# A change to a kernel

A Trainium2 kernel in raw Bass. Each change is traced through the code before it is run; then its result is given, and at the end why.

## The inputs

The reference program's inputs, by name, type and shape:

~~~text
x: float32 [2, 1024, 256]
ctx_1024: float32 [2, 64, 256]
L0_attn_W_in: float32 [256, 64]
L0_attn_b_in: float32 [64]
L0_attn_W_gate: float32 [256, 256]
L0_attn_b_gate: float32 [256]
L0_attn_W_out: float32 [256, 256]
L0_attn_b_out: float32 [256]
L0_attn_A: float32 [64, 64]
L0_attn_Bm: float32 [64, 64]
L0_attn_C: float32 [256, 64]
L0_attn_D: float32 [256, 64]
L0_xattn_Wq: float32 [256, 256]
L0_xattn_bq: float32 [256]
L0_xattn_Wk: float32 [256, 256]
L0_xattn_bk: float32 [256]
L0_xattn_Wv: float32 [256, 256]
L0_xattn_bv: float32 [256]
L0_xattn_Wo: float32 [256, 256]
L0_xattn_bo: float32 [256]
L0_ffn_Wr: float32 [256, 8]
L0_ffn_br: float32 [8]
L0_ffn_W_up: float32 [4, 256, 682]
L0_ffn_b_up: float32 [4, 682]
L0_ffn_W_down: float32 [8, 682, 256]
L0_ffn_b_down: float32 [8, 256]
~~~

## The kernel

This version passes the check below. Parts that the changes do not touch are left out, as marked.

~~~python
from contextlib import ExitStack
import concourse.bass as bass
from concourse import mybir
def decoder_block(
    nc, x, ctx, w_in, b_in, w_gate, b_gate, w_out, b_out, a_mat, b_mat, c_mat, d_mat,
    wq, bq, wk, bk, wv, bv, wo, bo, wr, br, w_up, b_up, w_down, b_down, out,
):
    F32, F32R, BF16 = mybir.dt.float32, mybir.dt.float32r, mybir.dt.bfloat16
    F16 = mybir.dt.float16
    I32, U32 = mybir.dt.int32, mybir.dt.uint32
    I16 = mybir.dt.int16
    ALU, ACT, AX = mybir.AluOpType, mybir.ActivationFunctionType, mybir.AxisListType
    B, T, D = x.shape
    P = 128
    KC = D // P
    TOK = B * T
    L = 8
    CH = T // L
    NT = TOK // P
# ... lines 20 to 22 left out
    NS = w_in.shape[1]
# ... lines 24 to 26 left out
    PR = HD // 2
    E = wr.shape[1]
    TOP = TOK // E
# ... lines 30 to 32 left out
    FC = -(-F // P)
# ... lines 34 to 36 left out
    RW = D + E
    EPS = 1e-5
# ... lines 39 to 55 left out
    with es:
# ... lines 57 to 61 left out
        def place(name, shape, dt, at=None):
            size = 2 if dt in (BF16, F16, I16) else 4
            for s in shape[1:]:
                size *= s
            size = -(-size // 32) * 32
            if at is None:
                at = top[0]
                top[0] += size
            assert at + size <= 229344, (name, at + size)
            t = nc.alloc_sbuf_tensor_at(name, shape, dt, offset=at)
            offset_of[name] = at
            end_of[name] = at + size
            return t
        offset_of, end_of = {}, {}
        ident = place("ident", [P, P], F32)
# ... lines 77 to 90 left out
        half_mask = place("half_mask", [P, 2], F32)
# ... lines 92 to 106 left out
        warm = place("warm", [P, 1], F32)
# ... lines 108 to 123 left out
        bn6 = place("bn6", [P, 3 * NT, 6], F32)
        mean_var = place("mean_var", [P, 3 * NT, 2], F32)
        var_eps = place("var_eps", [P, 3 * NT], F32)
        neg_half = place("neg_half", [P, 4], F32)
        rstd = place("rstd", [P, 3 * NT], F32)
        shift = place("shift", [P, 3 * NT], F32)
        lgt = place("lgt", [P, NT, E], F32)
        X = place("X", [P, NT, RW], F32)
# ... lines 132 to 175 left out
        stage = [offset_of["QS"]]
# ... lines 177 to 200 left out
        FTH = place("FTH", [P, 4, KC, TOP], F32R, offset_of["X"])
        FTL = place("FTL", [P, 4, KC, TOP], F32R, end_of["FTH"])
        MH = place("MH", [P, 4, FC, TOP], F32R)
        ML = place("ML", [P, 4, FC, TOP], F32R)
        OHH = place("OHH", [P, PAIRS, NT, 16, PAIR], F16, offset_of["MH"] + 2 * FC * TOP * 4)
        OHL = place("OHL", [P, PAIRS, NT, 16, PAIR], F16, end_of["OHH"])
        OHT = place("OHT", [P, PAIRS, NT, 16, PAIR], F16, end_of["OHL"])
        token_b = place("token_b", [P, NT, PR_ROWS], F16, offset_of["MH"] + FC * TOP * 4)
        assert end_of["OHT"] <= end_of["MH"]
        WUR = place("WUR", [P, 2, KC, FP], F32)
# ... lines 211 to 216 left out
        Y = place("Y", [P, NT, D], F32)
        ROWS = [place("ROWS0", [P, TOK], F32R, offset_of["WUR"]), place("ROWS1", [P, TOK], F32R)]
        row_id = place("row_id", [P, TOK], I32, offset_of["Y"])
        own_row = place("own_row", [P, 2], F32)
        OUTH = place("OUTH", [P, 2, D], F32R, end_of["ROWS0"])
# ... lines 222 to 229 stand in the diff
        LV = place("LV", [P, P], F32)
        left = place("left", [P, 2, P], F32)
        junk = place("junk", [P, 2, P], BF16)
        junk_a = place("junk_a", [P, P], BF16)
# ... lines 234 to 251 left out
        bank = [es.enter_context(nc.psum_tensor(f"bank{k}", [P, 512], F32)) for k in range(8)]
# ... lines 253 to 256 left out
        def sem(name):
            return es.enter_context(nc.semaphore(name))
# ... lines 259 to 269 left out
        for g in UNITS:
            for which, stage in ((1, "z1"), (2, "z2")):
                if live(g, stage):
                    norm_order.append((which, g - LAG[stage]))
        norm_order += [(3, t) for t in range(NT)]
        norm_at = {what: k for k, what in enumerate(norm_order)}
        turn_of, uses = {}, [0] * 8
        def product(name, k):
            turn_of[name] = (k, uses[k])
            uses[k] += 1
# ... lines 280 to 377 left out
        for e in range(E):
            expert_steps.append(("up", e, 0))
            if e:
                expert_steps.append(("dn", e - 1))
            if 0 < e < E - 1:
                expert_steps.append(("gt", e + 1))
            expert_steps.append(("up", e, 1))
            if e == 0:
                expert_steps.append(("gt", 1))
# ... lines 387 to 392 stand in the diff
            if step == ("gt", 0):
                product("first_rows", 3)
            if step[0] == "gt":
                product(step, 5 + step[1] % 2)
            if step[0] == "dn":
# ... lines 398 to 404 stand in the diff
            k, u = turn_of[name]
            eng.wait_ge(filled[k], u + 1)
        def wait_moved(eng, name):
            k, u = turn_of[name]
            eng.wait_ge(moved[k], u + 1)
# ... lines 410 to 419 left out
        def added(t):
            q, i = divmod(t, 2)
            return Y[:, t, :] if q < BY_PE else bank_of(("sum", q))[:, i * D:(i + 1) * D]
# ... lines 423 to 435 left out
        km_made = sem("km_made")
        kf_made, kh_made, kl_made, ks_in, sel_made, vb_made, vb_init = [
            sem(n) for n in ("kf_made", "kh_made", "kl_made", "ks_in", "sel_made", "vb_made", "vb_init")]
# ... lines 439 to 444 stand in the diff
        q_hi, qs_in = sem("q_hi"), [sem("qs_in0"), sem("qs_in1")]
        bo_added = sem("bo_added")
        rec_made = sem("rec_made")
# ... lines 448 to 470 left out
        outh_made = sem("outh_made")
        dve_step, act_step, pool_step = sem("dve_step"), sem("act_step"), sem("pool_step")
        def chain(eng, s):
            count = [0]
            def link(ins):
                count[0] += 1
                ins.then_inc(s, 1)
                eng.wait_ge(s, count[0])
# ... lines 479 to 483 left out
        def _(sp):
            xr = by_tiles(x.rearrange("b t d -> (b t) d"))
            for n in range(NB):
# ... lines 487 to 489 left out
                sp.dma_start(X[:, TPB * n:TPB * (n + 1), 0:D], xr[:, b, j0:j0 + TPB, :]).then_inc(x_in[n], 16)
# ... lines 491 to 576 left out
            for b in range(B):
                sp.dma_start(by_tiles(summed)[:, b], X[:, NT // B * b:NT // B * (b + 1), 0:D]).then_inc(summed_out, 16)
            sp.wait_ge(routed_made, 1)
            for b in range(B):
                sp.dma_start(by_tiles(routed)[:, b], X[:, NT // B * b:NT // B * (b + 1), :]).then_inc(routed_out, 16)
# ... lines 582 to 586 left out
            load_down(E - 1)
            for e in range(E - 1):
                sp.wait_ge(scattered[e], 32)
            ys = summed.rearrange("(p i) d -> p i d", p=P)
# ... lines 591 to 602 stand in the diff
            sp.wait_ge(routed_out, 16 * B)
        @block.gpsimd
        def _(pool):
            link = chain(pool, pool_step)
# ... lines 607 to 609 left out
            link(pool.memset(ident[:], 0.0))
            pool.affine_select(out=ident[:], in_=ident[:], compare_op=ALU.not_equal, fill=1.0,
# ... lines 612 to 614 left out
            pool.tensor_copy(mx_s[NS:P, NS:P], ident[NS:P, NS:P]).then_inc(mx_made, 1)
# ... lines 616 to 619 left out
            link(pool.memset(neg_half[:], -0.5))
# ... lines 621 to 623 left out
            for j, f in enumerate((-1.0, -1.0, -1.0, -2.0, -1.0, 2.25, 0.0, 0.0)):
# ... lines 625 to 648 left out
            for k, row in enumerate((FR, 2 * FR, 3 * FR, 3 * FR + 1)):
# ... lines 650 to 666 left out
            for c in range(KC):
                wait_moved(pool, ("kt", c))
                for b in range(B):
                    pool.tensor_tensor(
                        KM[:, b, c], kt_s[:, c, b * SE:(b + 1) * SE].unsqueeze(1).to_broadcast([P, HD // KC, SE]),
                        mask_hi3[:].unsqueeze(2).to_broadcast([P, HD // KC, SE]), ALU.mult).then_inc(km_made, 1)
# ... lines 673 to 675 left out
            pool.tensor_tensor(kl_s[:], kf_s[:], kh_s[:].bitcast(F32), ALU.subtract).then_inc(kl_made, 1)
            pool.wait_ge(kl_made, 1)
            def scale(k, width=1, shifted=True):
                at = slice(k, k + width)
                pool.wait_ge(ln_var, k + width)
                link(pool.tensor_scalar(var_eps[:, at].unsqueeze(2), mean_var[:, at, 1:2], EPS, None, ALU.add))
                pool.tensor_tensor(rstd[:, at], var_eps[:, at], neg_half[:, 0:width], ALU.pow).then_inc(ln_pool, 1)
                scaled[0] += 1
                pool.wait_ge(ln_pool, scaled[0])
                if shifted:
                    pool.tensor_scalar(shift[:, k:k + 1], mean_var[:, k, 0:1], rstd[:, k:k + 1], -1.0,
                                       ALU.mult, ALU.mult).then_inc(ln_scale, 1)
            for g in UNITS:
# ... lines 689 to 691 left out
                if n is not None:
# ... lines 693 to 695 left out
                    xs = X[:, TPB * n:TPB * (n + 1), 0:D]
                    pool.tensor_tensor(xs, xs, bo_all[:].unsqueeze(1).to_broadcast([P, TPB, D]), ALU.add)\
                        .then_inc(bo_added, 1)
                if live(g, "z2"):
                    t = g - LAG["z2"]
                    k = norm_at[2, t]
                    scale(k, shifted=False)
                    if t < BY_POOL:
                        pool.tensor_scalar(X[:, t, 0:D], X[:, t, 0:D], mean_var[:, k, 0:1], rstd[:, k:k + 1],
                                           ALU.subtract, ALU.mult).then_inc(ln2_out, 1)
            phase2_over(pool)
            pool.memset(WUR[:, :, :, F + 2 * FR:FP], 0.0).then_inc(wu_zero, 1)
            def up_low(g):
                pool.wait_ge(wu_hi, g + 1)
                pool.tensor_tensor(WUL[:, g % 2], WUR[:, g % 2], WUH[:, g % 2].bitcast(F32), ALU.subtract)\
                    .then_inc(wu_lo_pool, 1)
            def down_low(e):
                pool.wait_ge(wd_hi, e + 1)
                if e >= 3:
                    wait_filled(pool, ("dn", e - 3, 1))
                last = WDR[:, e % 2, FC - 1]
                pool.tensor_scalar(last, last, stack_low[:, 1:2], None, ALU.mult).then_inc(wd_masked, 1)
                pool.tensor_tensor(WDL[:, e % 3, 0:FC - 1], WDR[:, e % 2, 0:FC - 1],
                                   WDH[:, e % 3, 0:FC - 1].bitcast(F32), ALU.subtract)
                pool.wait_ge(wd_masked, e + 1)
                pool.tensor_tensor(WDL[:, e % 3, FC - 1], last, WDH[:, e % 3, FC - 1].bitcast(F32), ALU.add)\
# ... lines 722 to 736 left out
            for e in range(E - 1):
                if e:
                    pool.wait_ge(scattered[e - 1], 32)
                for h in range(2):
                    wait_moved(pool, ("dn", e, h))
# ... lines 742 to 749 stand in the diff
            with nc.allow_non_contiguous_dma(reason="short bias columns"):
                act.wait_ge(win_zero, 1)
                act.dma_start(win_s[:, :, NS:P], w_in.rearrange("(c p) n -> p c n", p=P)).then_inc(win_in, 16)
                act.dma_start(ab_s[0:NS, :], a_mat).then_inc(ab_in, 16)
# ... lines 754 to 756 left out
            def whole(w, src, arrived):
                act.wait_ge(arrived, 16)
                act.activation(w[0][:], src[:], ACT.Copy).then_inc(w_hi, 1)
            whole(WIN, win_s, win_in)
            def x_high(n):
                for c in range(KC):
                    wait_filled(act, ("xt", n, c))
                    act.activation(XH[:, n, c], bank_of(("xt", n, c))[:], ACT.Copy).then_inc(xh_made, 1)
            x_high(0)
            for n in range(NB):
# ... lines 767 to 771 left out
                act.activation(HU[NS:P, n * BLK:(n + 1) * BLK], bank_of(("u", n))[NS:P, :], ACT.Identity,
                               bias=b_in_c[NS:P, :]).then_inc(sem_moved(("u", n)), 1)
                m = POWERS[n]
                wait_filled(act, ("tw", m))
                act.activation(TW[:, n + 1, :], bank[5][0:NS, 0:NS], ACT.Copy).then_inc(moved[5], 1)
# ... lines 777 to 779 left out
            def gate_out(g):
                n, c = g // 2, g % 2
                wait_filled(act, ("gate", g))
                act.activation(G[:, n, c], bank_of(("gate", g))[:], ACT.Sigmoid,
                               bias=b_gate_c[:, c:c + 1]).then_inc(sem_moved(("gate", g)), 1)
            for i in range(L):
                if POWER_AT.get(i, 256) < 256:
                    m = POWER_AT[i]
                    wait_filled(act, ("tw", m))
                    act.activation(TW[:, 4 + i, :], bank[5][0:NS, 0:NS], ACT.Copy).then_inc(moved[5], 1)
                if i == 0:
                    act.wait_ge(bias1_in, 16 * 3)
                if i == 1:
                    wait_filled(act, "cd")
                    act.activation(cdt_s[:], bank[0][:, 0:D], ACT.Copy).then_inc(moved[0], 1)
                    wait_filled(act, "ctx")
                    for c in range(KC):
                        got = bank[1][:, c * P:(c + 1) * P].rearrange("p (b s) -> p b s", b=B)
                        last = act.activation(ctd_s[:, c], got.unsqueeze(2).to_broadcast([P, B, 2, SE]), ACT.Copy)
                    last.then_inc(moved[1], 1)
                if i == 4:
                    wait_filled(act, "w1")
                    act.activation(W1[:], bank[3][:, 0:D], ACT.Copy).then_inc(moved[3], 1)
# ... lines 803 to 807 left out
            for k in range(len(LEVELS)):
# ... lines 809 to 811 left out
                if k in KT_AT:
                    c = KT_AT[k]
                    wait_filled(act, ("kt", c))
                    act.activation(kt_s[:, c], bank[c][:, 0:B * SE], ACT.Identity, bias=bk_c[:, c:c + 1])\
                        .then_inc(moved[c], 1)
                if k == 2:
# ... lines 818 to 820 left out
                    for h in range(2):
                        act.activation(kf_s[:, :, :, h, :], got, ACT.Copy, scale=half_mask[:, h:h + 1])\
                            .then_inc(kf_made, 1)
                if k == 3:
                    act.wait_ge(kf_made, 2)
                    act.activation(kh_s[:], kf_s[:], ACT.Copy).then_inc(kh_made, 1)
# ... lines 827 to 836 stand in the diff
                    act.wait_ge(km_made, 4)
                if j == 0 and m == 1:
                    wait_filled(act, ("q", 0, KC - 1))
                    wait_filled(act, ("q", 1, KC - 1))
# ... lines 841 to 843 left out
                act.activation(PT[m % 2][:, j, :], bank_of(("sc", m, j))[:], ACT.Exp, scale=SCALE)\
# ... lines 845 to 848 left out
            for g in UNITS:
                n = block_of(g, "x1t")
                if n is not None:
                    for c in range(KC):
# ... lines 853 to 856 left out
                        act.activation(X1[n][:, c], bank[c][:], ACT.Copy).then_inc(moved[c], 1)
                if live(g - 1, "z1"):
                    normalise(1, g - 1 - LAG["z1"])
                for q in GATE_UNITS.get(g, ()):
                    gate_out(q)
                for half in range(2):
# ... lines 863 to 865 left out
                    if half == 0 and block_of(g, "nmt") is not None:
# ... lines 867 to 874 left out
                        elif n >= 2:
                            wait_filled(act, ("sc", n - 2, 1))
                        act.activation(QS[KQ:P, n % 2, 0, :], bank[0][0:32, :], ACT.Copy).then_inc(qm_made, 1)
                        act.activation(NMT[0:32, n % 2, :], bank[0][0:32, :], ACT.Copy).then_inc(moved[0], 1)
                        wait_moved(act, ("nmt", n))
                        act.activation(QS[KQ:P, n % 2, 1, :], NMT[0:32, n % 2, :].bitcast(F32), ACT.Copy)\
                            .then_inc(qm_made, 1)
                for c in range(KC):
                    n = block_of(g - c, "q")
                    if n is not None:
# ... lines 885 to 888 left out
                        act.activation(QH[:, n % 2, c], bank_of(("q", n, c))[:], ACT.Identity,
                                       bias=bq_c[:, c:c + 1]).then_inc(q_hi, 1)
                if live(g, "att"):
# ... lines 892 to 895 left out
                    act.activation(ATH[:, t % 2], bank_of(("att", t))[:, 0:D], ACT.Copy).then_inc(ath_made, 1)
                n = batch_of(g, 0)
                if n is not None:
# ... lines 899 to 901 left out
                    act.activation(LGT[:], bank_of(("lg", n))[:, 0:P], ACT.Copy).then_inc(sem_moved(("lg", n)), 1)
# ... lines 903 to 914 left out
            act.activation(X[:, :, D:RW], S2[:], ACT.Copy).then_inc(routed_made, 1)
            def down_high(e, part=None):
                if part in (None, 0):
                    act.wait_ge(wd_in[e % 2], 80 * (e // 2 + 1))
                    if e >= 3:
                        wait_filled(act, ("dn", e - 3, 1))
# ... lines 921 to 923 left out
                if part in (None, 3):
                    act.activation(WDH[:, e % 3, FC - 1], WDR[:, e % 2, FC - 1], ACT.Identity,
                                   bias=stack_one[:, 1:2], scale=stack_sign[:, 1:2]).then_inc(wd_hi, 1)
            def up_high(g, part=None, half=None):
# ... lines 928 to 933 left out
                if part is None:
                    act.activation(WUH[:, g % 2], WUR[:, g % 2], ACT.Copy).then_inc(wu_hi, 1)
# ... lines 936 to 948 left out
            for r in range(ROUNDS):
# ... lines 950 to 954 left out
                with nc.allow_low_precision(reason="whole numbers up to 128"):
                    act.activation(junk_a[:], values, ACT.Sign, bias=back[:, r - 1:r] if r else first[:],
                                   accum_out=cnt[:, r, 2:3]).then_inc(cnt_act, 1)
# ... lines 958 to 962 left out
            act.activation(warm[:], half_mask[:, 0:1], ACT.Silu)
            def middle_high(e, p):
                o = bank_of(("up", e, p))
# ... lines 966 to 968 left out
                for i in range(2):
                    f = 2 * p + i
                    w = P if f < FC - 1 else 3 * FR
                    last = act.activation(mid[0:w, i], mid[0:w, i], ACT.Silu, bias=b_up_c[0:w, g, f:f + 1])
                last.then_inc(mid_made, 1)
                if e >= 4 and p == 0:
                    wait_filled(act, ("dn", e - 4, 1))
                act.wait_ge(mid_made, FPAIRS * e + p + 1)
                if p < FPAIRS - 1:
                    act.activation(MH[:, e % 4, 2 * p:2 * p + 2], mid, ACT.Copy).then_inc(mh_made, 1)
                else:
                    act.activation(MH[:, e % 4, FC - 2], mid[:, 0], ACT.Copy)
                    act.activation(MH[:, e % 4, FC - 1], mid[:, 1], ACT.Identity, bias=stack_one[:, 0:1],
                                   scale=stack_sign[:, 0:1]).then_inc(mh_made, 1)
            for step in expert_steps:
                e = step[1]
                if step[0] == "gt":
                    if e == 0:
                        wait_filled(act, "first_rows")
                        act.activation(FTH[:, 0, :, 0:P], bank_of("first_rows")[:, 0:TOP].rearrange("p (c n) -> p c n", c=KC),
                                       ACT.Copy).then_inc(fth_made, 1)
# ... lines 990 to 992 left out
                    got = bank_of(step)[:, :].rearrange("p (c n) -> p c n", c=KC)
                    at = slice(P if e == 0 else 0, TOP)
                    act.activation(FTH[:, e % 4, :, at], got[:, :, at], ACT.Copy).then_inc(fth_made, 1)
# ... lines 996 to 999 left out
                    if step[2] == 1 and e % GS == 0 and 2 <= e // GS + 1 < NG:
                        up_high(e // GS + 1)
            for h in range(2):
# ... lines 1003 to 1010 stand in the diff
            def turn(name):
                k, u = turn_of[name]
                assert order[k] == u, name
                order[k] += 1
                if u:
                    pe.wait_ge(moved[k], u)
                return bank[k]
# ... lines 1018 to 1026 left out
            def keep_busy(b, n):
                for _ in range(n):
                    pe.matmul(bank[b][:, :], ones_b[:], ones_b[:].unsqueeze(1).to_broadcast([P, 4, P]),
                              start=True, stop=True)
            ALLP = slice(None)
            def power(m):
                l = POWERS.index(m)
                o = turn(("pw", m))
# ... lines 1035 to 1042 left out
                if m < 256:
                    o = turn(("tw", m))
                    pe.matmul(o[0:NS, 0:NS], own, TW[:, l, :], start=True, stop=True).then_inc(filled[5], 1)
            def x_transposed(n):
                pe.wait_ge(x_in[n], 16)
                for c in range(KC):
                    o = turn(("xt", n, c))
                    for s in range(TPB):
                        last = pe.transpose(o[:, s * P:(s + 1) * P], X[:, TPB * n + s, c * P:(c + 1) * P], ident[:])
# ... lines 1052 to 1056 left out
            for n in range(NB):
                if n + 1 < NB:
                    x_transposed(n + 1)
                if n == 0:
                    pe.wait_ge(ab_in, 48)
                    o = turn("ab")
                    pe.transpose(o[0:NS, 0:P], ab_s[:, :], ident[:]).then_inc(filled[3], 1)
# ... lines 1064 to 1178 left out
            def transposed(n):
                pe.wait_ge(ln1_out, TPB * (n + 1))
# ... lines 1181 to 1265 left out
            def logits_transposed(n):
                o = turn(("lgt", n))
                wait_moved(pe, ("lg", n))
                pe.transpose(o[:, 0:P], LGT[:], ident[:]).then_inc(sem_filled(("lgt", n)), 1)
# ... lines 1270 to 1312 left out
            pe.transpose(o[:, 0:P], S2[:].rearrange("p t e -> p (t e)"), ident[:]).then_inc(filled[0], 1)
# ... lines 1314 to 1366 left out
            def tokens(e):
# ... lines 1368 to 1375 left out
                for c in range(KC):
                    for h in range(1 if e == 0 else 0, 2):
                        last = pe.transpose(o[:, (2 * c + h) * P:(2 * c + h + 1) * P],
                                            XG[:, 2 * e + h, c * P:(c + 1) * P], ident[:])
                last.then_inc(sem_filled(("gt", e)), 1)
            def up(e, p):
# ... lines 1382 to 1390 left out
                o = turn(("up", e, p))
                for i in range(2):
                    f = 2 * p + i
                    cols = slice(f * P, (f + 1) * P)
                    if (e, p, i) == (0, 0, 0):
                        for n, (w, x) in enumerate(((WUH, FTH), (WUL, FTH), (WUH, FTL))):
# ... lines 1397 to 1407 left out
            def down(e):
                pe.wait_ge(wd_hi, e + 1)
                wait_down_low(pe, e)
                for h, p in ((0, 0), (1, 0), (0, 1), (0, 2), (1, 1), (1, 2)):
                    o = turn(("dn", e, h)) if p == 0 else bank_of(("dn", e, h))
                    if h == 0:
                        wait_moved(pe, ("up", e, p))
                    cols = slice(h * P, (h + 1) * P)
                    for f in range(2 * p, 2 * p + 2):
                        if f < FC - 1:
                            for k, (a, b) in enumerate(((MH, WDH), (MH, WDL), (ML, WDH))):
# ... lines 1419 to 1423 left out
            for kind, *at in expert_steps:
                {"gt": tokens, "up": up, "dn": down}[kind](*at)
                if (kind, *at) == ("up", 0, 1):
                    slot_numbers(PAIRS - 1)
# ... lines 1428 to 1449 stand in the diff
            link = chain(dve, dve_step)
            def low(w, src, n):
                dve.wait_ge(w_hi, n)
                dve.tensor_tensor(w[1][:], src[:], w[0][:].bitcast(F32), ALU.subtract).then_inc(w_lo, 1)
            low(WIN, win_s, 1)
            def x_low(n):
                for c in range(KC):
                    dve.wait_ge(xh_made, KC * n + c + 1)
                    dve.tensor_tensor(XL[:, n, c], bank_of(("xt", n, c))[:], XH[:, n, c].bitcast(F32), ALU.subtract)\
                        .then_inc(sem_moved(("xt", n, c)), 1)
            def head_rows():
# ... lines 1461 to 1465 left out
                dve.tensor_scalar(half_mask[:, 0:1], pf[:, 0:1], 0.0, None, ALU.is_equal)
                dve.tensor_scalar(half_mask[:, 1:2], pf[:, 0:1], 1.0, None, ALU.is_equal)
# ... lines 1468 to 1486 left out
            def masks(part):
# ... lines 1488 to 1494 left out
                if part == 1:
                    dve.tensor_copy(pf[:, 2:6], pbits[:, 2:6])
                    link(dve.tensor_copy(ident_b[:], ident[:]))
# ... lines 1498 to 1523 left out
                if part == 9:
# ... lines 1525 to 1527 left out
                    dve.tensor_scalar(junk_m[:], col_f[:, 0:1], 0.0, None, ALU.mult).then_inc(masks_made, 1)
# ... lines 1529 to 1542 left out
            for k, d in enumerate(LEVELS):
# ... lines 1544 to 1552 left out
                if k in V_AT:
# ... lines 1554 to 1557 left out
                    got, bias = [w.rearrange("p (j h d) -> p j h d", j=PR, h=2) for w in (bank[4 + b][:, 0:D], bv_all[:])]
# ... lines 1559 to 1564 left out
            for q in range(4):
# ... lines 1566 to 1570 left out
                dve.tensor_tensor(to, to, got, ALU.add).then_inc(sem_moved(name), 1)
# ... lines 1572 to 1579 left out
            def add(which, t, name):
                if t % TPB == 0:
                    dve.wait_ge(xb_added if which == 1 else bo_added, t // TPB + 1)
                wait_filled(dve, name)
                r = X[:, t, 0:D]
                dve.tensor_tensor(r, bank_of(name)[:, 0:D], r, ALU.add).then_inc(sem_moved(name), 1)
            def statistics(which, t, name):
                wait_moved(dve, name)
                k = norm_at[which, t]
                dve.bn_stats(bn6[:, k, :], X[:, t, 0:D]).then_inc(ln_stats, 1)
            def mean_variance(which, t):
                k = norm_at[which, t]
                dve.wait_ge(ln_stats, k + 1)
                dve.bn_aggr(mean_var[:, k, :], bn6[:, k, :]).then_inc(ln_var, 1)
# ... lines 1594 to 1623 left out
            def second_normalise(t):
                k = norm_at[2, t]
                dve.wait_ge(ln_pool, k + 1)
                dve.tensor_scalar(X[:, t, 0:D], X[:, t, 0:D], mean_var[:, k, 0:1], rstd[:, k:k + 1],
                                  ALU.subtract, ALU.mult).then_inc(ln2_out_dve, 1)
            def largest(part):
# ... lines 1630 to 1632 left out
                dve.tensor_tensor(lm[:, at], lgt[:, at], mxl[:, at].unsqueeze(2).to_broadcast([P, at.stop - at.start, E]),
                                  ALU.subtract).then_inc(lm_made, 1)
            def probabilities(part):
# ... lines 1636 to 1639 left out
                dve.tensor_tensor(S2[:, at], ex[:, at], rcp[:, at].unsqueeze(2).to_broadcast([P, at.stop - at.start, E]),
                                  ALU.mult).then_inc(s2_made, 1)
            def weighted_sums(t):
                return bank_of(("pv", t))[:, 0:34 * PR].rearrange("p (h d) -> p h d", d=DK + 1)
            def inverse_sums(t):
                wait_filled(dve, ("pv", t))
                dve.reciprocal(REC[:, t % 2, :].unsqueeze(2), weighted_sums(t)[:, :, DK:DK + 1]).then_inc(rec_made, 1)
# ... lines 1647 to 1724 left out
            def counts(r):
                values, moved_back = so_far(r)
                for j in range(2):
                    reached = step_table[:, r, 3 + j:4 + j].to_broadcast([P, P])
                    last = dve.scalar_tensor_tensor(junk[:, j, :], values, moved_back, reached, ALU.add, ALU.is_ge,
                                                    accum_out=cnt[:, r, j:j + 1])
# ... lines 1731 to 1738 left out
            for r in range(ROUNDS):
# ... lines 1740 to 1748 left out
                if r == 1:
                    wait_moved(dve, "st")
                    h = HIGH_ROUNDS
                    dve.tensor_scalar(low_bits, bits[:, 1], 3 * (STEP[h - 1] - STEP[h]) - (UNIT[h - 1] - UNIT[h]) / 2,
                                      None, ALU.add).then_inc(rest_made, 1)
# ... lines 1754 to 1756 left out
                if r == ROUNDS - 1:
                    dve.tensor_reduce(low_part[:], back[:, HIGH_ROUNDS:r], AX.X, ALU.add).then_inc(left_made, 1)
# ... lines 1759 to 1761 left out
                dve.scalar_tensor_tensor(junk_n[:], bank_of(name)[:, 0:3], TOP - 0.5, steps[:, r, 0:3], ALU.is_ge,
                                         ALU.mult, accum_out=back[:, r:r + 1]).then_inc(sem_moved(name), 1)
# ... lines 1764 to 1775 left out
            dve.tensor_tensor(eq[:], ge[:], gt[:], ALU.subtract).then_inc(equal_in, 1)
            dve.tensor_tensor_scan(flat(cig), flat(reset_g), flat(gt), 0.0, ALU.mult, ALU.add).then_inc(above_in, 1)
            dve.wait_ge(equal_in, 1)
            dve.tensor_tensor_scan(flat(cie), flat(reset_e), flat(eq), 0.0, ALU.mult, ALU.add).then_inc(equal_in, 1)
            wait_filled(dve, "pg")
            dve.tensor_scalar(flat(slot_g), bank[4][:, 0:P], FAR - 1.0, None, ALU.add).then_inc(moved[4], 1)
            wait_filled(dve, "pe")
            wait_moved(dve, "pg")
            dve.scalar_tensor_tensor(slot[:].rearrange("p t e -> p e t"), bank[5][:, 0:P].rearrange("p (e t) -> p e t", e=E),
                                     FAR - 1.0, slot_g[:], ALU.add, ALU.min).then_inc(moved[5], 1)
# ... lines 1786 to 1799 left out
            def numbered(k):
# ... lines 1801 to 1803 left out
                dve.tensor_tensor(OHT[:, k].rearrange("p t s e -> p (t s e)"), OHL[:, k].rearrange("p t s e -> p (t s e)"),
                                  token_b[:].rearrange("p t s -> p (t s)"), ALU.mult).then_inc(onehot_made, 1)
# ... lines 1806 to 1829 left out
            def experts_out(e):
                for h in range(2):
                    s = 2 * e + h
                    wait_filled(dve, ("dn", e, h))
                    if e >= 2:
                        dve.wait_ge(scattered[e - 2], 32)
                    dve.tensor_scalar(OUT[:, s % 4, :], bank[3 + h][:, 0:D], XG[:, s, D + e:D + e + 1], None,
                                      ALU.mult).then_inc(moved[3 + h], 1)
# ... lines 1838 to 1850 left out
            def down_low(e):
                dve.wait_ge(wd_hi, e + 1)
                dve.tensor_tensor(WDL[:, e % 3, 0:FC - 1], WDR[:, e % 2, 0:FC - 1],
                                  WDH[:, e % 3, 0:FC - 1].bitcast(F32), ALU.subtract)
                dve.scalar_tensor_tensor(WDL[:, e % 3, FC - 1], WDR[:, e % 2, FC - 1], stack_low[:, 1:2],
                                         WDH[:, e % 3, FC - 1].bitcast(F32), ALU.mult, ALU.add)\
                    .then_inc(wd_lo_dve, 1)
            for step in expert_steps:
                e = step[1]
                if step[0] == "gt":
                    got = bank_of(step)[:, :].rearrange("p (c n) -> p c n", c=KC)
                    if e == 0:
                        dve.wait_ge(fth_made, 1)
                        dve.tensor_tensor(FTL[:, 0, :, 0:P], bank_of("first_rows")[:, 0:TOP].rearrange("p (c n) -> p c n", c=KC),
                                          FTH[:, 0, :, 0:P].bitcast(F32), ALU.subtract).then_inc(sem_moved("first_rows"), 1)
                    dve.wait_ge(fth_made, e + 2)
                    at = slice(P if e == 0 else 0, TOP)
                    dve.tensor_tensor(FTL[:, e % 4, :, at], got[:, :, at], FTH[:, e % 4, :, at].bitcast(F32),
                                      ALU.subtract).then_inc(sem_moved(step), 1)
# ... lines 1870 to 1872 left out
                if step[0] == "up":
# ... lines 1874 to 1880 left out
                    if step[2] == 2 and e % GS == 0 and e // GS + 1 < NG:
                        g = e // GS + 1
                        dve.wait_ge(wu_hi, g + 1)
                        dve.tensor_tensor(WUL[:, g % 2], WUR[:, g % 2], WUH[:, g % 2].bitcast(F32),
                                          ALU.subtract).then_inc(wu_lo_dve, 1)
                    if step[2] == 2 and e in (E - 3, E - 2):
# ... lines 1887 to 1889 left out
                        dve.tensor_scalar(ROWS[h][:], row_id[:], own_row[:, h:h + 1], None, ALU.is_equal)\
                            .then_inc(rows_made, 1)
                if step[0] == "dn" and e < E - 1:
                    experts_out(e)
            for h in range(2):
                dve.wait_ge(outh_made, h + 1)
                dve.scalar_tensor_tensor(OUTL[:, h], bank[3 + h][:, 0:D], XG[:, NT - 2 + h, D + E - 1:D + E],
                                         OUTH[:, h].bitcast(F32), ALU.mult, ALU.subtract).then_inc(moved[3 + h], 1)
            def last_sum(q):
                if q < BY_PE:
                    dve.wait_ge(y_in[q], 16)
# ... lines 1901 to 1944 stand in the diff
           "L0_ffn_br", "L0_ffn_W_up", "L0_ffn_b_up", "L0_ffn_W_down", "L0_ffn_b_down"]
def kernel(**inputs):
    import numpy as np
# ... lines 1948 to 1958 left out
~~~

## The check

Each version is built for the chip and then run in the instruction-level simulator with its race detector on. The run must end, and the outputs must be finite and agree with the reference within bounds. A version can fail by a data race, a semaphore race, a deadlock, NaN or inf, wrong values, a read of memory that it has not written, or a refusal by the build. The simulator fills memory that was never written with NaN and refuses most reads of bytes that still belong to an earlier tile.

## Change 1, to the kernel above

~~~diff
--- before.py
+++ after.py
@@ -222,8 +222,10 @@
         OUTL = place("OUTL", [P, 2, D], F32R, end_of["OUTH"])
         BY_PE = 4
         assert end_of["OUTL"] <= end_of["WUR"]
-        LAST_GROUPS = ((0, 4), (4, 4), (8, 4), (12, 2), (14, 2))
-        LAST_BY_ACT = 3
+        SPREAD_BY_ACT = 4
+        LAST_ORDER = (0, 1, 2, 4, 3, 5, 6, 7)
+        LAST_BY_ACT = 6
+        spread = place("spread", [P, 2], F32, offset_of["MH"])
         top[0] = offset_of["ML"]
         bits = place("bits", [P, 2, P], I32)
         HV = place("HV", [P, P], F32)
@@ -387,6 +389,7 @@
             expert_steps.append(("up", e, 2))
         expert_steps.append(("dn", E - 1))
         UP_BANKS = (0, 1, 2, 7)
+        SUM_BANKS = 6
         for step in expert_steps:
             if step[0] == "up":
                 product(step, UP_BANKS[(step[1] * FPAIRS + step[2]) % len(UP_BANKS)])
@@ -398,7 +401,7 @@
                 for h in range(2):
                     product(step + (h,), 3 + h)
         for q in range(NT // 2):
-            product(("sum", q), (5, 6, 0, 1, 2, 7)[q % 6])
+            product(("sum", q), (5, 6, 0, 1, 2, 7)[q % SUM_BANKS])
         def bank_of(name):
             return bank[turn_of[name][0]]
         def wait_filled(eng, name):
@@ -439,6 +442,7 @@
         KS_IN = 16 * 3 * (PR // KC)
         ln_stats, ln_var, ln_pool, ln_scale = sem("ln_stats"), sem("ln_var"), sem("ln_pool"), sem("ln_scale")
         ln3_shift, ln1_out, ln2_out = sem("ln3_shift"), sem("ln1_out"), sem("ln2_out")
+        spread_made = sem("spread_made")
         ln2_out_dve = sem("ln2_out_dve")
         ln3_out, ln3_out_dve = sem("ln3_out"), sem("ln3_out_dve")
         step_made = sem("step_made")
@@ -591,12 +595,14 @@
             for q in (0, 1, 4, 2, 5, 3, 6, 7):
                 sp.dma_start(Y[:, 2 * q:2 * q + 2, :], ys[:, 2 * q:2 * q + 2, :]).then_inc(y_in[q], 16)
             os_ = out.rearrange("b t d -> (b t) d").rearrange("(p i) d -> p i d", p=P)
-            for q in range(NT // 2):
-                by_act = LAST_GROUPS[LAST_BY_ACT][0]
-                if 2 * q < by_act:
-                    sp.wait_ge(ln3_out, 2 * q + 2)
+            for k, q in enumerate(LAST_ORDER):
+                if k < LAST_BY_ACT:
+                    sp.wait_ge(ln3_out, 2 * k + 2)
+                elif q < NT // 2 - 1:
+                    sp.wait_ge(ln3_out_dve, 2)
                 else:
-                    sp.wait_ge(ln3_out_dve, 2 * q + 2 - by_act)
+                    sp.wait_ge(ln3_out_dve, 3)
+                    sp.wait_ge(ln3_out, 2 * LAST_BY_ACT + 1)
                 sp.dma_start(os_[:, 2 * q:2 * q + 2, :], Y[:, 2 * q:2 * q + 2, :]).then_inc(y_out, 16)
             sp.wait_ge(y_out, 8 * NT)
             sp.wait_ge(summed_out, 16 * B)
@@ -742,8 +748,22 @@
                     pool.indirect_dma_start(
                         summed, bass.IndirectOffsetOnAxis(ap=idx[:, 2 * e + h:2 * e + h + 1].bitcast(U32), axis=0),
                         OUT[:, (2 * e + h) % 4, :], None, compute_op=ALU.add).then_inc(scattered[e], 16)
-            for t, count in LAST_GROUPS:
-                scale(2 * NT + t, count, shifted=False)
+            for n, q in enumerate(LAST_ORDER):
+                k = 2 * NT + 2 * q
+                at = slice(k, k + 2)
+                if q == SPREAD_BY_ACT:
+                    pool.wait_ge(spread_made, 2)
+                else:
+                    pool.wait_ge(ln_var, k + 2 - (2 if q > SPREAD_BY_ACT else 0))
+                link(pool.tensor_scalar(var_eps[:, at].unsqueeze(2), mean_var[:, at, 1:2], EPS, None, ALU.add))
+                pool.tensor_tensor(rstd[:, at], var_eps[:, at], neg_half[:, 0:2], ALU.pow).then_inc(ln_pool, 1)
+                pool.wait_ge(ln_pool, 2 * NT + n + 1)
+                for i in range(2):
+                    if n < LAST_BY_ACT or (q, i) == (NT // 2 - 1, 1):
+                        middle, back_to = (spread[:, i:i + 1], 16.0) if q == SPREAD_BY_ACT else \
+                            (mean_var[:, k + i, 0:1], -1.0)
+                        pool.tensor_scalar(shift[:, k + i:k + i + 1], middle, rstd[:, k + i:k + i + 1], back_to,
+                                           ALU.mult, ALU.mult).then_inc(ln3_shift, 1)
         @block.scalar
         def _(act):
             link = chain(act, act_step)
@@ -827,10 +847,9 @@
             gate_out(3)
             def normalise(which, t):
                 k = norm_at[which, t]
-                act.wait_ge(*((ln_scale, t + 1) if which == 1 else (ln3_shift, t // 4 + 1)))
-                r = Y[:, t, :] if which == 3 else X[:, t, 0:D]
-                act.activation(r, added(t) if which == 3 else r, ACT.Identity, bias=shift[:, k:k + 1], scale=rstd[:, k:k + 1])\
-                    .then_inc(ln1_out if which == 1 else ln3_out, 1)
+                act.wait_ge(ln_scale, t + 1)
+                r = X[:, t, 0:D]
+                act.activation(r, r, ACT.Identity, bias=shift[:, k:k + 1], scale=rstd[:, k:k + 1]).then_inc(ln1_out, 1)
             def exps(m, j):
                 if j == 0 and m == 0:
                     act.wait_ge(ks_in, KS_IN)
@@ -1003,8 +1022,25 @@
                 wait_filled(act, ("dn", E - 1, h))
                 act.activation(OUTH[:, h], bank[3 + h][:, 0:D], ACT.Copy, scale=XG[:, NT - 2 + h, D + E - 1:D + E])\
                     .then_inc(outh_made, 1)
-            for t in range(LAST_GROUPS[LAST_BY_ACT][0]):
-                normalise(3, t)
+            act.activation(warm[:], half_mask[:, 0:1], ACT.Square)
+            def spread_statistics(t):
+                i = t % 2
+                wait_filled(act, ("sum", t // 2))
+                link(act.activation(Y[:, t, :], added(t), ACT.Copy, scale=-1.0 / (16 * D), accum_out=spread[:, i:i + 1]))
+                act.activation(Y[:, t, :], added(t), ACT.Square, scale=1.0 / 16, bias=spread[:, i:i + 1],
+                               accum_out=mean_var[:, 2 * NT + t, 1:2]).then_inc(spread_made, 1)
+            def last_normalise(t, count):
+                k = 2 * NT + t
+                act.wait_ge(ln3_shift, count)
+                act.activation(Y[:, t, :], added(t), ACT.Identity, bias=shift[:, k:k + 1], scale=rstd[:, k:k + 1])\
+                    .then_inc(ln3_out, 1)
+            spread_statistics(2 * SPREAD_BY_ACT)
+            spread_statistics(2 * SPREAD_BY_ACT + 1)
+            act.wait_ge(spread_made, 2)
+            for n, q in enumerate(LAST_ORDER[:LAST_BY_ACT]):
+                last_normalise(2 * q, 2 * n + 1)
+                last_normalise(2 * q + 1, 2 * n + 2)
+            last_normalise(NT - 1, 2 * LAST_BY_ACT + 1)
         @block.tensor
         def _(pe):
             order = [0] * 8
@@ -1428,22 +1464,30 @@
                 if (kind, *at) == ("up", 0, 2):
                     row_numbers(PAIRS - 1)
             pe.wait_ge(rows_made, 2)
-            for h in range(2):
-                pe.wait_ge(outh_made, h + 1)
-                wait_moved(pe, ("dn", E - 1, h))
+            def rows_added(q, i, h):
+                o = bank_of(("sum", q))[:, i * D:(i + 1) * D]
+                t = slice((2 * q + i) * P, (2 * q + i + 1) * P)
+                pe.matmul(o, ROWS[h][:, t], OUTH[:, h], start=(h == 0), stop=False)
+                return pe.matmul(o, ROWS[h][:, t], OUTL[:, h], start=False, stop=(h == 1 and q < BY_PE))
+            pe.wait_ge(outh_made, 1)
+            wait_moved(pe, ("dn", E - 1, 0))
+            for q in range(SUM_BANKS):
+                turn(("sum", q))
+                rows_added(q, 0, 0)
+            pe.wait_ge(outh_made, 2)
+            wait_moved(pe, ("dn", E - 1, 1))
             for q in range(NT // 2):
-                o = turn(("sum", q))
+                if q >= SUM_BANKS:
+                    turn(("sum", q))
                 for i in range(2):
-                    at = slice(i * D, (i + 1) * D)
-                    t = slice((2 * q + i) * P, (2 * q + i + 1) * P)
-                    pe.matmul(o[:, at], ROWS[0][:, t], OUTH[:, 0], start=True, stop=False)
-                    pe.matmul(o[:, at], ROWS[0][:, t], OUTL[:, 0], start=False, stop=False)
-                    pe.matmul(o[:, at], ROWS[1][:, t], OUTH[:, 1], start=False, stop=False)
-                    last = pe.matmul(o[:, at], ROWS[1][:, t], OUTL[:, 1], start=False, stop=(q < BY_PE))
+                    if q >= SUM_BANKS or i == 1:
+                        rows_added(q, i, 0)
+                    last = rows_added(q, i, 1)
                     if q >= BY_PE:
                         if i == 0:
                             pe.wait_ge(y_in[q], 16)
-                        last = pe.matmul(o[:, at], ident[:], Y[:, 2 * q + i, :], start=False, stop=True)
+                        last = pe.matmul(bank_of(("sum", q))[:, i * D:(i + 1) * D], ident[:], Y[:, 2 * q + i, :],
+                                         start=False, stop=True)
                 last.then_inc(sem_filled(("sum", q)), 1)
         @block.vector
         def _(dve):
@@ -1901,44 +1945,34 @@
                     wait_filled(dve, ("sum", q))
                     r = Y[:, 2 * q:2 * q + 2, :].rearrange("p t d -> p (t d)")
                     dve.tensor_tensor(r, bank_of(("sum", q))[:], r, ALU.add).then_inc(sem_moved(("sum", q)), 1)
-            def last_statistics(group):
-                t0, count = LAST_GROUPS[group]
-                for t in range(t0, t0 + count):
-                    q = t // 2
-                    if t % 2 == 0:
-                        last_sum(q + 1)
-                        if q < BY_PE:
-                            wait_moved(dve, ("sum", q))
-                        else:
-                            wait_filled(dve, ("sum", q))
+            stats = [2 * NT]
+            def last_statistics(q):
+                if q < BY_PE:
+                    wait_moved(dve, ("sum", q))
+                else:
+                    wait_filled(dve, ("sum", q))
+                for t in (2 * q, 2 * q + 1):
                     dve.bn_stats(bn6[:, 2 * NT + t, :], added(t)).then_inc(ln_stats, 1)
-                    if t > t0:
-                        mean_variance(3, t - 1)
-                mean_variance(3, t0 + count - 1)
-            def last_shift(group):
-                t0, count = LAST_GROUPS[group]
-                at = slice(2 * NT + t0, 2 * NT + t0 + count)
-                dve.wait_ge(ln_pool, 2 * NT + group + 1)
-                dve.scalar_tensor_tensor(shift[:, at].unsqueeze(2), mean_var[:, at, 0:1], -1.0,
-                                         rstd[:, at].unsqueeze(2), ALU.mult, ALU.mult).then_inc(ln3_shift, 1)
-            def last_normalise(group):
-                t0, count = LAST_GROUPS[group]
-                dve.wait_ge(ln_pool, 2 * NT + group + 1)
-                for t in range(t0, t0 + count):
-                    k = 2 * NT + t
-                    dve.tensor_scalar(Y[:, t, :], added(t), mean_var[:, k, 0:1], rstd[:, k:k + 1],
-                                      ALU.subtract, ALU.mult).then_inc(ln3_out_dve, 1)
+                for t in (2 * q, 2 * q + 1):
+                    stats[0] += 1
+                    dve.wait_ge(ln_stats, stats[0])
+                    dve.bn_aggr(mean_var[:, 2 * NT + t, :], bn6[:, 2 * NT + t, :]).then_inc(ln_var, 1)
+            def last_normalise(t):
+                k = 2 * NT + t
+                dve.wait_ge(ln_pool, 2 * NT + LAST_ORDER.index(t // 2) + 1)
+                dve.tensor_scalar(Y[:, t, :], added(t), mean_var[:, k, 0:1], rstd[:, k:k + 1],
+                                  ALU.subtract, ALU.mult).then_inc(ln3_out_dve, 1)
             last_sum(0)
+            last_sum(1)
             last_statistics(0)
             last_statistics(1)
-            last_shift(0)
+            last_sum(2)
             last_statistics(2)
-            last_shift(1)
-            last_statistics(3)
-            last_statistics(4)
-            last_shift(2)
-            last_normalise(3)
-            last_normalise(4)
+            last_sum(3)
+            for q in (3, 5, 6, 7):
+                last_statistics(q)
+            for t in (NT - 4, NT - 3, NT - 2):
+                last_normalise(t)
 _INPUTS = ["x", "ctx_1024", "L0_attn_W_in", "L0_attn_b_in", "L0_attn_W_gate", "L0_attn_b_gate", "L0_attn_W_out",
            "L0_attn_b_out", "L0_attn_A", "L0_attn_Bm", "L0_attn_C", "L0_attn_D", "L0_xattn_Wq", "L0_xattn_bq",
            "L0_xattn_Wk", "L0_xattn_bk", "L0_xattn_Wv", "L0_xattn_bv", "L0_xattn_Wo", "L0_xattn_bo", "L0_ffn_Wr",
~~~

### Trace

1. Diff in order.
- Constants: `LAST_GROUPS` is replaced by `LAST_ORDER`, `SPREAD_BY_ACT = 4` and `LAST_BY_ACT = 6`. `spread` [P,2] F32 is laid on the start of `MH`.
- `SUM_BANKS = 6` names the old modulus. New semaphore `spread_made`.
- SP output loop: order and waits on `ln3_out`, `ln3_out_dve`.
- Pool tail: `var_eps`, `rstd` and `shift` per pair, with `ln_var`, `ln_pool`, `ln3_shift`.
- ACT: `normalise` serves norm 1 only; a Square warm, `spread_statistics` and `last_normalise` are added.
- PE: sum matmuls are split by `h`, over banks 5, 6, 0, 1, 2, 7, 5, 6.
- DVE: new statistics order, no shift, normalises tiles 12, 13, 14.

2. Sizes. A bank holds `[P, 512]` and two tiles of D, so D = 256. S2 flattened to 128 columns and the sums fit NT = 16, E = 8, TOP = 256. Thus 2*NT = 32, and q runs 0 to 7.

3. Does `spread` hit live MH data? Its 8 bytes lie in slot 0, used by experts 0 and 4. ACT first does `wait_filled(act, ("sum", t // 2))` with t = 8. PE completes matmuls in program order, so down(4) has read MH by then, and down(4) already depended on the DVE-made ML. ML begins after MH. The overlay is safe, and `top` does not move.

4. PE accumulation. Could the second half's `start=True` erase the first half's partial sum? For q = 0 the first pass starts columns 0:256 with OUTH[0], then adds OUTL[0]. In the main loop i = 0 adds h = 1; only then does i = 1 start columns 256:512. The Trainium skill's PSUM page says the start flag clears bits over the bank, not data. The first half is complete by then. For q = 4 the ident matmul of i = 0 also precedes the i = 1 start. For q = 6 each half runs whole. No partial sum is lost.

5. PE gates. h = 0 waits `outh_made` 1 and `("dn", 7, 0)` moved, which covers OUTL[0]. The h = 1 pair is waited before its first use. `turn` runs for q 0..5, then 6 and 7, so its assertion holds. Bank 5's second sum waits for DVE's `last_sum(0)`, bank 6's for `last_sum(1)`; both come first in DVE's tail. No cycle appears: sums 0 and 1 need only PE, `y_in` and earlier moves.

6. `ln_var` counts. DVE runs q = 0, 1, 2, 3, 5, 6, 7, reaching 34, 36, 38, 40, 42, 44, 46. Pool waits 34, 36, 38, then `spread_made` 2, then 40 for q = 3, 42 (44-2), 44, 46. They match. `stats[0]` starts at 32: the first waits are 33 and 34, the last 46, all from DVE's own `bn_stats` increments.

7. `ln_pool`: norms 1 and 2 leave 32, and the tail raises it to 33..40. DVE waits index(6)+1, so 39 for tiles 12 and 13, and 40 for tile 14. `ln3_shift` gets 12 for n = 0..5 and one more for tile 15. ACT waits 1..12, then 13. No missing increment.

8. Output DMAs. For k = 0..5 SP waits `ln3_out` 2, 4, ..., 12, in ACT's own order. Pair 6 waits DVE 2; pair 7 waits DVE 3 and ACT 13. Eight DMAs give 128 = `8 * NT`.

9. The spread arithmetic. Copy with scale -1/(16*256) accumulates -mean/16. Square of x/16 + spread is ((x-mean)/16)^2; its sum over 256 is the variance. `shift` is spread*rstd*16 = -mean*rstd. The other tiles use -1.0 times the mean. Both are right. For q = 4, `mean_var[..., 0]` is never written, but Pool reads only 1:2 of it and takes `spread` as the middle.

10. Same-engine hazards on ACT. The Copy that makes `spread` goes through `link`, so Square's bias is awaited. Y[:, 8] is written three times: the link separates the first two, `act.wait_ge(spread_made, 2)` the last. PE's read of Y[:, 8] as the ident operand precedes the filled increment. Pool links `var_eps` and waits `ln_pool` before reading `rstd`.

11. Y hazards for pairs 0..3. ACT overwrites Y[:, t] only after `ln3_shift`, which follows Pool's `ln_var` wait, hence after `bn_aggr` and its `bn_stats`. SP's loads were awaited through `y_in`. This chain holds.

12. PSUM readers from q = 4, where `added(t)` is a bank. Bank 2 (q = 4): ACT alone. Bank 7 (q = 5): DVE statistics, then ACT behind `ln3_shift`. Bank 5 (second use, q = 6): DVE alone. Bank 6 (second use, q = 7): DVE does `bn_stats` on both tiles, then normalises tile 14 from columns 0:256 while ACT normalises tile 15 from columns 256:512. Is anything between these two?

13. DVE's tile 14 waits only `ln_pool` >= 40. ACT's tile 15 waits `ln3_shift` >= 13, given by Pool after its own `ln_pool` 40 wait. ACT never waits on `ln3_out_dve`, and DVE never waits on `ln3_out`. Both are therefore released by the same Pool step, one short Pool operation apart. A 256-element PSUM read on DVE lasts several hundred ns, so overlap is likely unless tiles 12 and 13 or ACT's tile 11 delay one of them a good deal. The PSUM page says a ScalarE read with a VectorE read of one bank and quadrant collides even at disjoint columns. The old tail gave banks 5 and 6 to DVE alone: ACT stopped at t = 11.

14. Other operands. `neg_half[:, 0:2]` fits its 4 columns. Pool's operands are all SBUF. `warm` takes a Square of `half_mask`, as the Silu before it did. Accumulator outputs are F32, and so are Y's. Nothing suggests a build refusal.

15. Weighing: counts, values, accumulation and SBUF lifetimes close. The remaining fault is the unordered pair on bank 6, `last_normalise(14)` on DVE against `last_normalise(NT - 1)` on ACT. They share no bytes and both only read, so a detector that looks only for overlapping bytes with a write would let it through. By the chip's bank rule it is a conflict that no wait orders. The forecast is a PSUM bank conflict in the tail, with real doubt about whether read against read is reported.

Verdict before the run: it fails with a data race (chance of passing: 48 in 100).

### Result

The version failed with a data race.

~~~text
PsumBankConflict: PSUM bank conflict (core 0): Activation READ(bank6) and the earlier DVE READ(bank6) both use PSUM bank 6, partitions 0-31, and nothing orders them: the earlier instruction is DVE instruction #540 and engine Activation is only synchronized with DVE instructions through #537.
Prior Instruction I-4809 : DVE TensorScalarPtr wait:S[ln_pool]>=40 out=[dt.float32@Y_184_set+3584:[[4096, 128], [1, 256]]] in=[dt.float32@bank6_set:[[512, 128], [1, 256]], dt.float32@mean_var_98_set+92:[[96, 128], [1, 1]], dt.float32@rstd_101_set+46:[[48, 128], [1, 1]]] op0=AluOpType.subtract reverse0=False op1=AluOpType.mult reverse1=False apply_transpose=False is_tensor_scalar_addr=False is_scalar_tensor_tensor=False is_tensor_tensor_scan=False negate_second_output=False  update:S[ln3_out_dve]++1
Current Instruction I-1592 : ACT Activation wait:S[ln3_shift]>=13 out=[dt.float32@Y_184_set+3840:[[4096, 128], [1, 256]]] in=[dt.float32@bank6_set+256:[[512, 128], [1, 256]], dt.float32@shift_102_set+47:[[48, 128], [1, 1]], dt.float32@rstd_101_set+47:[[48, 128], [1, 1]], 0] func=ActivationFunctionType.Identity  update:S[ln3_out]++1
~~~

## Trying a fix

Steps 12, 13 and 15 found it: DVE #540, released by `ln_pool` >= 40, reads bank 6 for tile 14; ACT I-1592, released by `ln3_shift` >= 13, reads it for tile 15. ACT is ordered only through #537. It needs DVE's third `ln3_out_dve`.

~~~diff
--- before.py
+++ after.py
@@ -1041,4 +1041,5 @@
                 last_normalise(2 * q, 2 * n + 1)
                 last_normalise(2 * q + 1, 2 * n + 2)
+            act.wait_ge(ln3_out_dve, 3)
             last_normalise(NT - 1, 2 * LAST_BY_ACT + 1)
         @block.tensor
~~~

Tile 14's instruction gives the third and last `ln3_out_dve`, so ACT's tile 15 now reads bank 6 after it. DVE's three tail normalises wait only on `ln_pool`, and Pool needs nothing from ACT's normalise of tile 15 before raising it to 40, so no cycle appears. No count or space total changes. Banks 2, 5 and 7 already have one reader or an ordered pair. The doubt left is a second fault that the first one hid, such as in the new accumulator outputs. Chance of passing: 88 in 100.

The patched version passed the check.

The run confirms that the added wait orders bank 6's two readers, with no deadlock and no second fault reported; the patched version was not run on a chip. It cures the fault and adds only the order needed for this split of tiles. It gives up the overlap of ACT's tile 15 with DVE's tile 14. SP's wait for three `ln3_out_dve` before pair 7 is now implied by its wait for thirteen `ln3_out`.

## Why change 1 failed

The rule that decides the case stands in the message and in the Trainium skill's PSUM page: two engines' accesses to one bank and 32-partition quadrant need an order, two reads included. The old tail left tiles 12 to 15 to DVE alone.

A chip would be harmed whenever the reads overlap: the page measures error 1004 and wrong data for ScalarE against VectorE reads at disjoint columns.

The trace in hindsight. Step 13 decided it, by naming the two tiles, their thresholds and the missing wait between ACT and DVE. The counts of steps 6 to 8 hold when recounted. The result settles the doubt in step 15: the checker does report read against read on disjoint columns. Step 3 leaned partly on left-out lines for ML's dependence on MH; the first message does not test it, and the patched version passed with that overlay in place. The trace named no second fault, and the run of the patched version showed none.

To carry over. When a change lets two of TensorE, ScalarE and VectorE access one PSUM bank in the same 32-partition quadrant, look for waits that order the two accesses, even if both only read and their columns are disjoint.
